# Regrouping the group-norm statistics batches and reordering the Vector and GpSimd prologue around them

A Trainium2 kernel in raw Bass, reviewed for correctness before it was run.

## The reference

~~~python
import numpy as np
import jax
import jax.numpy as jnp
def _softmax(x, axis=-1):
    return jax.nn.softmax(x, axis=axis)
def _gelu(x):
    return jax.nn.gelu(x, approximate=True)
def _silu(x):
    return jax.nn.silu(x)
def _sigmoid(x):
    return jax.nn.sigmoid(x)
def _layernorm(x, axis=-1, eps=1e-05):
    m = jnp.mean(x, axis=axis, keepdims=True)
    v = jnp.var(x, axis=axis, keepdims=True)
    return (x - m) / jnp.sqrt(v + eps)
def _scatter_add(tgt, idx, src, axis=0):
    return tgt.at[idx].add(src)
def _segment_sum(src, seg, n):
    return jax.ops.segment_sum(src, seg, n)
kernel_name = 'mk_conv_preact_d1_conv_nchw256_r2_446599'
def setup_inputs(seed: int=0):
    np.random.seed(seed)
    _w = jnp.asarray
    def _rec_inputs():
        import jax
        import jax.numpy as jnp
        _gk = jax.random.key(seed)
        x = 7.22e-05 + 1 * jax.random.normal(jax.random.fold_in(_gk, 1), (8, 128, 32, 32), jnp.float32)
        return x
    x = _rec_inputs()
    def _L0_conv_setup():
        import jax, jax.numpy as jnp
        import numpy as np
        from jax import lax
        B, C, H, W = (8, 128, 32, 32)
        def _conv1d(x, w, b):
            y = lax.conv_general_dilated(x, w, (1,), ((1, 1),), dimension_numbers=('NCH', 'OIH', 'NCH'))
            return y + b[None, :, None]
        def _gru_step(x, h, wih, whh):
            gi = x @ wih.T
            gh = h @ whh.T
            ir, iz, i_n = jnp.split(gi, 3, axis=-1)
            hr, hz, h_n = jnp.split(gh, 3, axis=-1)
            r = jax.nn.sigmoid(ir + hr)
            z = jax.nn.sigmoid(iz + hz)
            n = jnp.tanh(i_n + r * h_n)
            return (1.0 - z) * n + z * h
        def _direction(xs, wih, whh, cw, cb):
            T, b, c, L = xs.shape
            def step(h, xr):
                xi = xr.transpose(0, 2, 1).reshape(b * L, c)
                out = _gru_step(xi, h, wih, whh)
                ctx = out.reshape(b, L, c).transpose(0, 2, 1)
                h_new = jnp.tanh(_conv1d(ctx, cw, cb)).transpose(0, 2, 1).reshape(b * L, c)
                return (h_new, ctx)
            h0 = jnp.zeros((b * L, c), xs.dtype)
            _, ctxs = lax.scan(step, h0, xs)
            return ctxs
        key = jax.random.key(seed)
        ks = jax.random.split(key, 20)
        s = 1.0 / np.sqrt(C)
        d = {'x': jax.random.normal(ks[0], (B, C, H, W), jnp.float32)}
        names = ['d', 'u', 'l', 'r']
        for i, nm in enumerate(names):
            d[f'wih_{nm}'] = jax.random.normal(ks[1 + 4 * i], (3 * C, C), jnp.float32) * s
            d[f'whh_{nm}'] = jax.random.normal(ks[2 + 4 * i], (3 * C, C), jnp.float32) * s
            d[f'cw_{nm}'] = jax.random.normal(ks[3 + 4 * i], (C, C, 3), jnp.float32) * s
            d[f'cb_{nm}'] = jnp.zeros((C,), jnp.float32)
        d['w_comb'] = jax.random.normal(ks[17], (C, 4 * C), jnp.float32) * (1.0 / np.sqrt(4 * C))
        d['b_comb'] = jnp.zeros((C,), jnp.float32)
        return d
    _L0_conv_all = _L0_conv_setup()
    _L0_conv_in = {k: v for k, v in _L0_conv_all.items() if k in ('wih_d', 'whh_d', 'cw_d', 'cb_d', 'wih_u', 'whh_u', 'cw_u', 'cb_u', 'wih_l', 'whh_l', 'cw_l', 'cb_l', 'wih_r', 'whh_r', 'cw_r', 'cb_r', 'w_comb', 'b_comb')}
    del _L0_conv_all
    return {'x': x, 'L0_conv_wih_d': _L0_conv_in['wih_d'], 'L0_conv_whh_d': _L0_conv_in['whh_d'], 'L0_conv_cw_d': _L0_conv_in['cw_d'], 'L0_conv_cb_d': _L0_conv_in['cb_d'], 'L0_conv_wih_u': _L0_conv_in['wih_u'], 'L0_conv_whh_u': _L0_conv_in['whh_u'], 'L0_conv_cw_u': _L0_conv_in['cw_u'], 'L0_conv_cb_u': _L0_conv_in['cb_u'], 'L0_conv_wih_l': _L0_conv_in['wih_l'], 'L0_conv_whh_l': _L0_conv_in['whh_l'], 'L0_conv_cw_l': _L0_conv_in['cw_l'], 'L0_conv_cb_l': _L0_conv_in['cb_l'], 'L0_conv_wih_r': _L0_conv_in['wih_r'], 'L0_conv_whh_r': _L0_conv_in['whh_r'], 'L0_conv_cw_r': _L0_conv_in['cw_r'], 'L0_conv_cb_r': _L0_conv_in['cb_r'], 'L0_conv_w_comb': _L0_conv_in['w_comb'], 'L0_conv_b_comb': _L0_conv_in['b_comb']}
def reference(x, L0_conv_wih_d, L0_conv_whh_d, L0_conv_cw_d, L0_conv_cb_d, L0_conv_wih_u, L0_conv_whh_u, L0_conv_cw_u, L0_conv_cb_u, L0_conv_wih_l, L0_conv_whh_l, L0_conv_cw_l, L0_conv_cb_l, L0_conv_wih_r, L0_conv_whh_r, L0_conv_cw_r, L0_conv_cb_r, L0_conv_w_comb, L0_conv_b_comb):
    import jax
    import jax.numpy as jnp
    def _L0_conv_ref(x, wih_d, whh_d, cw_d, cb_d, wih_u, whh_u, cw_u, cb_u, wih_l, whh_l, cw_l, cb_l, wih_r, whh_r, cw_r, cb_r, w_comb, b_comb):
        import jax, jax.numpy as jnp
        import numpy as np
        from jax import lax
        B, C, H, W = (8, 128, 32, 32)
        def _conv1d(x, w, b):
            y = lax.conv_general_dilated(x, w, (1,), ((1, 1),), dimension_numbers=('NCH', 'OIH', 'NCH'))
            return y + b[None, :, None]
        def _gru_step(x, h, wih, whh):
            gi = x @ wih.T
            gh = h @ whh.T
            ir, iz, i_n = jnp.split(gi, 3, axis=-1)
            hr, hz, h_n = jnp.split(gh, 3, axis=-1)
            r = jax.nn.sigmoid(ir + hr)
            z = jax.nn.sigmoid(iz + hz)
            n = jnp.tanh(i_n + r * h_n)
            return (1.0 - z) * n + z * h
        def _direction(xs, wih, whh, cw, cb):
            T, b, c, L = xs.shape
            def step(h, xr):
                xi = xr.transpose(0, 2, 1).reshape(b * L, c)
                out = _gru_step(xi, h, wih, whh)
                ctx = out.reshape(b, L, c).transpose(0, 2, 1)
                h_new = jnp.tanh(_conv1d(ctx, cw, cb)).transpose(0, 2, 1).reshape(b * L, c)
                return (h_new, ctx)
            h0 = jnp.zeros((b * L, c), xs.dtype)
            _, ctxs = lax.scan(step, h0, xs)
            return ctxs
        b, c, h, w = x.shape
        xs_h = x.transpose(2, 0, 1, 3)
        ctx_above = _direction(xs_h, wih_d, whh_d, cw_d, cb_d).transpose(1, 2, 0, 3)
        ctx_below = _direction(xs_h[::-1], wih_u, whh_u, cw_u, cb_u)[::-1].transpose(1, 2, 0, 3)
        xs_w = x.transpose(3, 0, 1, 2)
        _unused_left = _direction(xs_w, wih_l, whh_l, cw_l, cb_l)
        ctx_left = _direction(xs_w[::-1], wih_r, whh_r, cw_r, cb_r)[::-1].transpose(1, 2, 3, 0)
        ctx_right = jnp.zeros_like(ctx_left)
        context_map = jnp.concatenate([ctx_above, ctx_below, ctx_left, ctx_right], axis=1)
        out = jnp.einsum('bchw,oc->bohw', context_map, w_comb) + b_comb[None, :, None, None]
        return out
    def _gn(v, G=32, eps=1e-05):
        B_, C_, H_, W_ = v.shape
        g = v.reshape(B_, G, C_ // G, H_, W_)
        m = jnp.mean(g, axis=(2, 3, 4), keepdims=True)
        s = jnp.var(g, axis=(2, 3, 4), keepdims=True)
        return ((g - m) / jnp.sqrt(s + eps)).reshape(v.shape)
    def _ln_c(v, eps=1e-06):
        m = jnp.mean(v, axis=1, keepdims=True)
        s = jnp.var(v, axis=1, keepdims=True)
        return (v - m) / jnp.sqrt(s + eps)
    def _ln_t(v, eps=1e-05):
        m = jnp.mean(v, axis=-1, keepdims=True)
        s = jnp.var(v, axis=-1, keepdims=True)
        return (v - m) / jnp.sqrt(s + eps)
    def _to_tokens(v):
        B_, C_, H_, W_ = v.shape
        return v.reshape(B_, C_, H_ * W_).transpose(0, 2, 1)
    def _from_tokens(t, like):
        B_, C_, H_, W_ = like.shape
        return t.transpose(0, 2, 1).reshape(B_, C_, H_, W_)
    x = x + _L0_conv_ref(_gn(x), L0_conv_wih_d, L0_conv_whh_d, L0_conv_cw_d, L0_conv_cb_d, L0_conv_wih_u, L0_conv_whh_u, L0_conv_cw_u, L0_conv_cb_u, L0_conv_wih_l, L0_conv_whh_l, L0_conv_cw_l, L0_conv_cb_l, L0_conv_wih_r, L0_conv_whh_r, L0_conv_cw_r, L0_conv_cb_r, L0_conv_w_comb, L0_conv_b_comb)
    return x
_drawn_inputs = setup_inputs
def setup_inputs(seed=0):
    import zlib
    import numpy as np
    out = dict(_drawn_inputs(seed))
    spreads = {'L0_conv_cb_d': (0.0, 0.1),
     'L0_conv_cb_u': (0.0, 0.272),
     'L0_conv_cb_l': (0.0, 0.1),
     'L0_conv_cb_r': (0.0, 0.1),
     'L0_conv_b_comb': (0.0, 0.1)}
    factors = {}
    for name, (base, spread) in spreads.items():
        noise = np.random.default_rng([zlib.crc32(name.encode()), seed]).standard_normal(out[name].shape)
        drawn = base * np.exp(spread * noise) if base else spread * noise
        out[name] = jnp.asarray(drawn.astype(out[name].dtype))
    for name, factor in factors.items():
        out[name] = (out[name] * factor).astype(out[name].dtype)
    return out
~~~

## The kernel before

This version passed the check below.

~~~python
import concourse.bass as bass
import concourse.mybir as mybir
B, C, H, W = 8, 128, 32, 32
GROUPS = 32
GROUP_C = C // GROUPS
LINE = W
STEPS = H
COLS = B * LINE
PAD = LINE + 2
SPACE = H * W
DIRS = 3
GATES = 3
TAPS = 3
DIR_BLOCKS = 2 * GATES + TAPS
BLOCKS = DIRS + DIRS * DIR_BLOCKS
SETS = 2 * DIRS + 1
EPS = 1e-5
ACT_SCALE = 512.0
W_TOP = 2.0 ** 14
LEAST_SUM = 2.0 ** -100
HI, LO = 0, 1
COMB = DIRS
OUT_COLS = 512
CHUNK_ROWS = OUT_COLS // W
CHUNKS_B = SPACE // OUT_COLS
RING = 4
BATCHES = ((0, 4), (4, 7), (7, 8))
def build(nc, x_d, w_d, bias_d, out_d):
    from contextlib import ExitStack
    f32, f16, i32 = mybir.dt.float32, mybir.dt.float16, mybir.dt.int32
    ALU, ACT, AX = mybir.AluOpType, mybir.ActivationFunctionType, mybir.AxisListType
    with ExitStack() as ctx:
        def sb(name, shape, dt):
            return ctx.enter_context(nc.sbuf_tensor(name, shape, dt))
        def sem(name):
            return ctx.enter_context(nc.semaphore(name))
        def per_dir(name):
            return [sem(f"{name}_{k}") for k in range(DIRS)]
        ctx_store = [sb(f"ctx_store_{k}", [C, 2, STEPS, B, PAD], f16) for k in range(DIRS)]
        x_rows = sb("x_rows", [C, 2, H, B, W], f16)
        x_col = sb("x_col", [C, 2, B, H], f16)
        x32 = sb("x32", [C, B, H, W], f32)
        w_parts = sb("w_parts", [C, 2, BLOCKS, C], f16)
        rz = [sb(f"rz_{k}", [C, 2, COLS], f32) for k in range(DIRS)]
        npre = [sb(f"npre_{k}", [C, COLS], f32) for k in range(DIRS)]
        nval = [sb(f"nval_{k}", [C, COLS], f32) for k in range(DIRS)]
        hval = [sb(f"hval_{k}", [C, COLS], f32) for k in range(DIRS)]
        context = [sb(f"context_{k}", [C, B, PAD], f32) for k in range(DIRS)]
        h_parts = [sb(f"h_parts_{k}", [C, 2, COLS], f16) for k in range(DIRS)]
        biases = sb("biases", [C, DIRS + 1], f32)
        abs_sum = sb("abs_sum", [C, SETS], f32)
        allsum = sb("allsum", [C, SETS], f32)
        pow2 = sb("pow2", [C, SETS], f32)
        w_scale = sb("w_scale", [C, SETS], f32)
        descale = sb("descale", [C, SETS], f32)
        first_sigmoid = sb("first_sigmoid", [C, 1], f32)
        group_avg = sb("group_avg", [C, C], f32)
        stats = sb("stats", [C, B, CHUNKS_B, 6], f32)
        meanvar = sb("meanvar", [C, B, 2], f32)
        gmean = sb("gmean", [C, B], f32)
        dev = sb("dev", [C, B], f32)
        gvar = sb("gvar", [C, B], f32)
        minus_half = sb("minus_half", [C, B], f32)
        inv_std = sb("inv_std", [C, B], f32)
        x_scale = sb("x_scale", [C, B], f32)
        x_shift = sb("x_shift", [C, B], f32)
        def two_images(k, part):
            lines = slice(STEPS // 2, STEPS) if k == 0 else slice(0, STEPS // 2)
            return ctx_store[k][:, part, lines, :, :].rearrange("p t b l -> p (t b l)")[:, 0:4 * SPACE] \
                .bitcast(f32).rearrange("p (i h w) -> p i h w", i=2, h=H)
        x_norm = [two_images(k, part)[:, i, :, :] for k in (0, 2) for part in range(2) for i in range(2)]
        w32 = ctx_store[1][:].rearrange("p a t b l -> p (a t b l)")[:, 0:2 * BLOCKS * C] \
            .bitcast(f32).rearrange("p (n c) -> p n c", n=BLOCKS)
        magnitudes = ctx_store[2][:].rearrange("p a t b l -> p (a t b l)")[:, 0:2 * BLOCKS * C] \
            .bitcast(f32).rearrange("p (n c) -> p n c", n=BLOCKS)
        y_sb = x_rows[:].rearrange("p a h b w -> p (a h b w)").bitcast(f32) \
            .rearrange("p (n s) -> p n s", n=B * CHUNKS_B)
        def bank(name):
            return ctx.enter_context(nc.psum_tensor(name, [C, 512], f32))
        rz_bank = [bank(f"rz_bank_{k}") for k in range(DIRS)]
        n_bank = [bank(f"n_bank_{k}") for k in range(DIRS)]
        conv_bank = [bank(f"conv_bank_{i}") for i in range(2)]
        y_bank = [rz_bank[0], n_bank[0], rz_bank[1], n_bank[1]]
        w_loaded = [sem(f"w_loaded_{k}") for k in range(DIRS + 1)]
        bias_loaded = sem("bias_loaded")
        x_loaded = [sem(f"x_loaded_{b}") for b in range(B)]
        pool_built = sem("pool_built")
        sides_zero = sem("sides_zero")
        stats_done = sem("stats_done")
        aggr_done = sem("aggr_done")
        mean_avg = sem("mean_avg")
        dve_chain = sem("dve_chain")
        spread_done = sem("spread_done")
        var_avg = sem("var_avg")
        var_eps = sem("var_eps")
        pow_done = sem("pow_done")
        x_factor = sem("x_factor")
        x_normed = sem("x_normed")
        x_normed_act = sem("x_normed_act")
        x_hi_done = sem("x_hi_done")
        x_lo_pool = sem("x_lo_pool")
        x_lo_dve = sem("x_lo_dve")
        rest_hi_done = sem("rest_hi_done")
        rest_lo_done = sem("rest_lo_done")
        x_col_done = sem("x_col_done")
        sum_done = sem("sum_done")
        allsum_done = sem("allsum_done")
        scale_done = sem("scale_done")
        w_scaled = sem("w_scaled")
        w_hi_done = sem("w_hi_done")
        w_lo_done = sem("w_lo_done")
        rz_ready = per_dir("rz_ready")
        n_ready = per_dir("n_ready")
        conv_ready = per_dir("conv_ready")
        sig_done = per_dir("sig_done")
        rh_done = per_dir("rh_done")
        npre_done = per_dir("npre_done")
        n_done = per_dir("n_done")
        zn_done = per_dir("zn_done")
        ctx_done = per_dir("ctx_done")
        ctx_hi_done = per_dir("ctx_hi_done")
        ctx_lo_done = per_dir("ctx_lo_done")
        h_done = per_dir("h_done")
        h_hi_done = per_dir("h_hi_done")
        h_lo_done = per_dir("h_lo_done")
        y_ready = sem("y_ready")
        x_biased = sem("x_biased")
        y_summed = sem("y_summed")
        y_stored = sem("y_stored")
        def line(k, step):
            return step if k == 0 else step * -1 + (STEPS - 1)
        def lagged(t, j, lag):
            return (j - lag) % DIRS, t + (j - lag) // DIRS
        def exists(step, last=STEPS - 1):
            return not isinstance(step, int) or 0 <= step <= last
        def is_first(step):
            return isinstance(step, int) and step == 0
        def blocks(eng, block):
            for t in (0, 1):
                for j in range(DIRS):
                    block(t, j)
            with eng.Fori(2, STEPS - 1) as t:
                for j in range(DIRS):
                    block(t, j)
            for t in (STEPS - 1, STEPS):
                for j in range(DIRS):
                    block(t, j)
        def ahead(eng, *operands):
            for x in operands:
                if isinstance(x, int):
                    continue
                if isinstance(x, bass.AP):
                    eng.lower_ap(x)
                else:
                    eng.compute_val(x)
        def context_lines(k, s, part):
            return ctx_store[k][:, part, line(k, s), :, :].rearrange("p b l -> p (b l)")
        def w_block(part, k, n):
            return w_parts[:, part, DIRS + k * DIR_BLOCKS + n, :]
        def gate_scale(k):
            return descale[:, k:k + 1]
        def residual(c):
            b, part = divmod(c, CHUNKS_B)
            return x32[:, b, part * CHUNK_ROWS:(part + 1) * CHUNK_ROWS, :].rearrange("p h w -> p (h w)")
        def conv_scale(k):
            return descale[:, DIRS + k:DIRS + k + 1]
        def edge_rows(ap):
            return ap.rearrange("p (g r) w -> p g r w", r=EDGE)[:, 0:H // EDGE:H // EDGE - 1, :, :]
        def last_columns(ap):
            return ap[:, EDGE:H - EDGE, W - LAST_COLS:W]
        def rest(ap):
            return ap[:, EDGE:H - EDGE, 0:W - LAST_COLS]
        block = ctx.enter_context(nc.Block())
        @block.sync
        def _(sp):
            for k in list(range(DIRS)) + [COMB]:
                lo, hi = (DIRS + k * DIR_BLOCKS, DIRS + (k + 1) * DIR_BLOCKS) if k != COMB else (0, DIRS)
                sp.dma_start(w32[:, lo:hi, :], w_d[:, lo * C:hi * C].rearrange("p (n c) -> p n c", c=C)) \
                    .then_inc(w_loaded[k], 16)
            for b in range(B):
                sp.dma_start(x32[:, b, :, :], x_d[b, :, :, :]).then_inc(x_loaded[b], 16)
            sp.dma_start(biases[:], bias_d).then_inc(bias_loaded, 16)
            for c in range(B * CHUNKS_B):
                b, part = divmod(c, CHUNKS_B)
                sp.wait_ge(y_summed, c + 1)
                sp.dma_start(out_d[b, :, part * CHUNK_ROWS:(part + 1) * CHUNK_ROWS, :]
                             .rearrange("c h w -> c (h w)"), y_sb[:, c, :]) \
                    .then_inc(y_stored, 16)
            sp.wait_ge(y_stored, 16 * B * CHUNKS_B)
        @block.gpsimd
        def _(pool):
            nc.gpsimd.memset(minus_half[:], -0.5)
            nc.gpsimd.memset(group_avg[:], 1.0 / GROUP_C).then_inc(pool_built, 1)
            groups = group_avg[:].rearrange("p (g c) -> p g c", g=GROUPS)
            pool.wait_ge(pool_built, 1)
            nc.gpsimd.affine_select(out=groups, in_=groups, compare_op=ALU.is_ge, fill=0.0, base=0,
                                    pattern=[[-GROUP_C, GROUPS], [0, GROUP_C]],
                                    channel_multiplier=1).then_inc(pool_built, 1)
            pool.wait_ge(pool_built, 2)
            nc.gpsimd.affine_select(out=groups, in_=groups, compare_op=ALU.is_ge, fill=0.0,
                                    base=GROUP_C - 1, pattern=[[GROUP_C, GROUPS], [0, GROUP_C]],
                                    channel_multiplier=-1).then_inc(pool_built, 1)
            for k in range(DIRS):
                nc.gpsimd.memset(context[k][:, :, 0:PAD:PAD - 1], 0.0).then_inc(sides_zero, 1)
            pool.wait_ge(sum_done, SETS)
            nc.gpsimd.partition_all_reduce(allsum[:], abs_sum[:], C, bass.bass_isa.ReduceOp.max) \
                .then_inc(allsum_done, 1)
            def inverse_deviation(n):
                first, end = BATCHES[n]
                pool.wait_ge(var_eps, n + 1)
                nc.gpsimd.tensor_tensor(out=inv_std[:, first:end], in0=gvar[:, first:end],
                                        in1=minus_half[:, first:end], op=ALU.pow).then_inc(pow_done, 1)
            def weights_lo(s):
                _, lo, hi = WEIGHT_SETS[s]
                pool.wait_ge(w_hi_done, s + 1)
                nc.gpsimd.tensor_tensor(out=w_parts[:, LO, lo:hi, :], in0=w32[:, lo:hi, :],
                                        in1=w_parts[:, HI, lo:hi, :], op=ALU.subtract) \
                    .then_inc(w_lo_done, 1)
            def image_lo(b, cells, hi_ready, value, done):
                pool.wait_ge(hi_ready, value)
                nc.gpsimd.tensor_tensor(out=cells(x_rows[:, LO, :, b, :]), in0=cells(x_norm[b]),
                                        in1=cells(x_rows[:, HI, :, b, :]), op=ALU.subtract).then_inc(done, 1)
            for s in range(4):
                weights_lo(s)
            inverse_deviation(0)
            for s in range(4, COMB_SET):
                weights_lo(s)
            inverse_deviation(1)
            for b in range(POOL_IMAGES):
                for cells in (edge_rows, last_columns):
                    image_lo(b, cells, x_hi_done, b + 1, x_lo_pool)
                if b == 0:
                    inverse_deviation(2)
            for b in range(B):
                if b < WHOLE_IMAGES:
                    image_lo(b, rest, x_hi_done, b + 1, rest_lo_done)
                else:
                    image_lo(b, rest, rest_hi_done, b - WHOLE_IMAGES + 1, rest_lo_done)
            weights_lo(COMB_SET)
        @block.scalar
        def _(act):
            act.wait_ge(pool_built, 1)
            nc.scalar.activation(first_sigmoid[:], minus_half[:, 0:1], ACT.Sigmoid)
            for k in range(DIRS + 1):
                act.wait_ge(w_loaded[k], 16)
                for n, lo, hi in WEIGHT_SETS[2 * k:2 * k + 2]:
                    nc.scalar.activation(magnitudes[:, lo:hi, :], w32[:, lo:hi, :], ACT.Abs,
                                         accum_out=abs_sum[:, n:n + 1]).then_inc(sum_done, 1)
            act.wait_ge(scale_done, 1)
            def scale_weights(s):
                n, lo, hi = WEIGHT_SETS[s]
                nc.scalar.activation(w32[:, lo:hi, :], w32[:, lo:hi, :], ACT.Copy,
                                     scale=w_scale[:, n:n + 1]).then_inc(w_scaled, 1)
            def weights_hi(s):
                _, lo, hi = WEIGHT_SETS[s]
                act.wait_ge(w_scaled, s + 1)
                nc.scalar.activation(w_parts[:, HI, lo:hi, :], w32[:, lo:hi, :], ACT.Copy) \
                    .then_inc(w_hi_done, 1)
            def normalise(b):
                act.wait_ge(x_factor, 1)
                nc.scalar.activation(x_norm[b], x32[:, b, :, :], ACT.Identity,
                                     bias=x_shift[:, b:b + 1], scale=x_scale[:, b:b + 1]) \
                    .then_inc(x_normed_act, 1)
            def image_hi(b):
                if b < ACT_IMAGES:
                    act.wait_ge(x_normed_act, b + 1)
                else:
                    act.wait_ge(x_normed, b - ACT_IMAGES + 1)
                if b < WHOLE_IMAGES:
                    nc.scalar.activation(x_rows[:, HI, :, b, :], x_norm[b], ACT.Copy).then_inc(x_hi_done, 1)
                else:
                    nc.scalar.activation(edge_rows(x_rows[:, HI, :, b, :]), edge_rows(x_norm[b]), ACT.Copy)
                    nc.scalar.activation(last_columns(x_rows[:, HI, :, b, :]), last_columns(x_norm[b]),
                                         ACT.Copy).then_inc(x_hi_done, 1)
            scale_weights(0)
            for s in range(COMB_SET):
                if s + 1 < COMB_SET:
                    scale_weights(s + 1)
                else:
                    normalise(0)
                weights_hi(s)
            for b in range(B):
                if b + 1 < ACT_IMAGES:
                    normalise(b + 1)
                image_hi(b)
            act.wait_ge(bias_loaded, 16)
            act.wait_ge(x_lo_pool, 2 * POOL_IMAGES)
            act.wait_ge(x_lo_dve, 2 * (B - POOL_IMAGES))
            act.wait_ge(sides_zero, DIRS)
            def column(s):
                nc.scalar.activation(x_col[:], x_rows[:, :, :, :, line(2, s)].rearrange("p a h b -> p a b h"),
                                     ACT.Copy).then_inc(x_col_done, 1)
            def gates(k, s):
                act.wait_ge(rz_ready[k], s + 1)
                nc.scalar.activation(rz[k][:].rearrange("p g c -> p (g c)"), rz_bank[k][:],
                                     ACT.Sigmoid, scale=gate_scale(k)).then_inc(sig_done[k], 1)
            def new_value(k, s):
                if is_first(s):
                    act.wait_ge(n_ready[k], 1)
                    nc.scalar.activation(nval[k][:], n_bank[k][:, 0:COLS], ACT.Tanh,
                                         scale=gate_scale(k)).then_inc(n_done[k], 1)
                else:
                    act.wait_ge(npre_done[k], s)
                    nc.scalar.activation(nval[k][:], npre[k][:], ACT.Tanh).then_inc(n_done[k], 1)
            def hidden(k, s):
                act.wait_ge(conv_ready[k], s + 1)
                nc.scalar.activation(hval[k][:], conv_bank[k % 2][:, 0:COLS], ACT.Tanh,
                                     bias=biases[:, k:k + 1], scale=conv_scale(k)).then_inc(h_done[k], 1)
            def context_hi(k, s):
                act.wait_ge(ctx_done[k], s + 1)
                nc.scalar.activation(context_lines(k, s, HI), context[k][:].rearrange("p b l -> p (b l)"),
                                     ACT.Copy, scale=ACT_SCALE).then_inc(ctx_hi_done[k], 1)
            def hidden_hi(k, s):
                act.wait_ge(h_done[k], s + 1)
                nc.scalar.activation(h_parts[k][:, HI, :], hval[k][:], ACT.Copy, scale=ACT_SCALE) \
                    .then_inc(h_hi_done[k], 1)
            def steps(t, j):
                now, nxt, before = lagged(t, j, 0), lagged(t, j, -1), lagged(t, j, 1)
                starting = is_first(t)
                if exists(now[1]):
                    ahead(act, now[1], now[1] + 1, line(*now) * (B * PAD))
                    new_value(*now)
                if exists(before[1], STEPS - 2) and not starting:
                    hidden(*before)
                if exists(nxt[1]):
                    gates(*nxt)
                if exists(now[1]):
                    context_hi(*now)
                if exists(before[1], STEPS - 2):
                    if starting:
                        hidden(*before)
                    hidden_hi(*before)
                if j == DIRS - 1 and exists(t + 1):
                    if isinstance(t, int) and t == 1:
                        act.wait_ge(w_lo_done, SETS)
                        act.wait_ge(rest_lo_done, B)
                    column(t + 1)
            column(0)
            scale_weights(COMB_SET)
            weights_hi(COMB_SET)
            gates(0, 0)
            blocks(act, steps)
            for c in range(B * CHUNKS_B):
                nc.scalar.activation(residual(c), residual(c), ACT.Identity,
                                     bias=biases[:, DIRS:DIRS + 1]).then_inc(x_biased, 1)
        @block.vector
        def _(dve):
            chained = [0]
            def chain(instruction):
                chained[0] += 1
                instruction.then_inc(dve_chain, 1)
                dve.wait_ge(dve_chain, chained[0])
            def image_stats(b):
                dve.wait_ge(x_loaded[b], 16)
                for i in range(CHUNKS_B):
                    rows = slice(i * CHUNK_ROWS, (i + 1) * CHUNK_ROWS)
                    nc.vector.bn_stats(out=stats[:, b, i, :],
                                       in_=x32[:, b, rows, :].rearrange("p h w -> p (h w)")) \
                        .then_inc(stats_done, 1)
                dve.wait_ge(stats_done, CHUNKS_B * (b + 1))
                nc.vector.bn_aggr(out=meanvar[:, b, :], in_=stats[:, b, :, :].rearrange("p i s -> p (i s)")) \
                    .then_inc(aggr_done, 1)
            def spread(n):
                ims = slice(*BATCHES[n])
                dve.wait_ge(mean_avg, n + 1)
                chain(nc.vector.tensor_copy(gmean[:, ims], conv_bank[0][:, ims]))
                chain(nc.vector.tensor_tensor(out=dev[:, ims], in0=meanvar[:, ims, 0], in1=gmean[:, ims],
                                              op=ALU.subtract))
                chain(nc.vector.tensor_tensor(out=dev[:, ims], in0=dev[:, ims], in1=dev[:, ims], op=ALU.mult))
                nc.vector.tensor_tensor(out=dev[:, ims], in0=dev[:, ims], in1=meanvar[:, ims, 1],
                                        op=ALU.add).then_inc(spread_done, 1)
            def variance(n):
                first, end = BATCHES[n]
                dve.wait_ge(var_avg, n + 1)
                nc.vector.tensor_scalar(gvar[:, first:end], conv_bank[0][:, B + first:B + end], EPS, None,
                                        ALU.add).then_inc(var_eps, 1)
            def factor(n):
                ims = slice(*BATCHES[n])
                dve.wait_ge(pow_done, n + 1)
                chain(nc.vector.tensor_scalar(x_scale[:, ims], inv_std[:, ims], ACT_SCALE, None, ALU.mult))
            def normalise(b):
                nc.vector.tensor_scalar(x_norm[b].rearrange("p h w -> p (h w)"),
                                        x32[:, b, :, :].rearrange("p h w -> p (h w)"),
                                        gmean[:, b:b + 1], x_scale[:, b:b + 1],
                                        ALU.subtract, ALU.mult).then_inc(x_normed, 1)
            def x_lo(b):
                dve.wait_ge(x_hi_done, b + 1)
                for cells in (edge_rows, last_columns):
                    nc.vector.tensor_tensor(out=cells(x_rows[:, LO, :, b, :]), in0=cells(x_norm[b]),
                                            in1=cells(x_rows[:, HI, :, b, :]),
                                            op=ALU.subtract).then_inc(x_lo_dve, 1)
            def weight_scales():
                dve.wait_ge(allsum_done, 1)
                chain(nc.vector.tensor_scalar(allsum[:], allsum[:], LEAST_SUM, None, ALU.max))
                chain(nc.vector.tensor_scalar(pow2[:].bitcast(i32), allsum[:].bitcast(i32), 0x7F800000, None,
                                              ALU.bitwise_and))
                chain(nc.vector.tensor_scalar(descale[:], pow2[:], 1.0 / (W_TOP * ACT_SCALE), None, ALU.mult))
                chain(nc.vector.reciprocal(w_scale[:], pow2[:]))
                nc.vector.tensor_scalar(w_scale[:], w_scale[:], W_TOP, None, ALU.mult).then_inc(scale_done, 1)
            image_stats(0)
            weight_scales()
            for b in range(1, 4):
                image_stats(b)
            spread(0)
            image_stats(4)
            variance(0)
            image_stats(5)
            factor(0)
            nc.vector.scalar_tensor_tensor(x_shift[:, 0:ACT_IMAGES], gmean[:, 0:ACT_IMAGES], -1.0,
                                           x_scale[:, 0:ACT_IMAGES], ALU.mult, ALU.mult).then_inc(x_factor, 1)
            image_stats(6)
            spread(1)
            normalise(3)
            variance(1)
            image_stats(7)
            spread(2)
            factor(1)
            normalise(4)
            variance(2)
            normalise(5)
            normalise(6)
            factor(2)
            normalise(7)
            for b in range(POOL_IMAGES, B):
                x_lo(b)
            for b in range(WHOLE_IMAGES, B):
                nc.vector.tensor_copy(rest(x_rows[:, HI, :, b, :]), rest(x_norm[b])).then_inc(rest_hi_done, 1)
            def lines(ap):
                return ap.rearrange("p (b l) -> p b l", b=B)
            def blend(k, s):
                zh, z = rz[k][:, 0, :], rz[k][:, 1, :]
                dve.wait_ge(n_done[k], s + 1)
                if is_first(s):
                    dve.wait_ge(sig_done[k], 1)
                nc.vector.scalar_tensor_tensor(nval[k][:], z, 1.0, nval[k][:], ALU.subtract,
                                               ALU.mult).then_inc(zn_done[k], 1)
                dve.wait_ge(zn_done[k], s + 1)
                if is_first(s):
                    nc.vector.tensor_scalar(context[k][:, :, 1:1 + LINE], lines(nval[k][:]), -1.0, None,
                                            ALU.mult).then_inc(ctx_done[k], 1)
                else:
                    nc.vector.tensor_tensor(out=context[k][:, :, 1:1 + LINE], in0=lines(zh),
                                            in1=lines(nval[k][:]), op=ALU.subtract).then_inc(ctx_done[k], 1)
            def reset_hidden(k, s):
                dve.wait_ge(sig_done[k], s + 1)
                dve.wait_ge(n_ready[k], s + 1)
                nc.vector.scalar_tensor_tensor(npre[k][:], n_bank[k][:, COLS:2 * COLS], gate_scale(k),
                                               rz[k][:, 0, :], ALU.mult, ALU.mult).then_inc(rh_done[k], 1)
            def context_lo(k, s):
                dve.wait_ge(ctx_hi_done[k], s + 1)
                nc.vector.scalar_tensor_tensor(
                    context_lines(k, s, LO), context[k][:].rearrange("p b l -> p (b l)"), ACT_SCALE,
                    context_lines(k, s, HI), ALU.mult, ALU.subtract).then_inc(ctx_lo_done[k], 1)
            def tanh_argument(k, s):
                dve.wait_ge(rh_done[k], s)
                nc.vector.scalar_tensor_tensor(npre[k][:], n_bank[k][:, 0:COLS], gate_scale(k),
                                               npre[k][:], ALU.mult, ALU.add).then_inc(npre_done[k], 1)
            def hidden_lo(k, s):
                dve.wait_ge(h_hi_done[k], s + 1)
                nc.vector.scalar_tensor_tensor(h_parts[k][:, LO, :], hval[k][:], ACT_SCALE,
                                               h_parts[k][:, HI, :], ALU.mult,
                                               ALU.subtract).then_inc(h_lo_done[k], 1)
            def z_times_h(k):
                nc.vector.tensor_tensor(out=rz[k][:, 0, :], in0=rz[k][:, 1, :], in1=hval[k][:], op=ALU.mult)
            def steps(t, j):
                now, nxt, before = lagged(t, j, 0), lagged(t, j, -1), lagged(t, j, 1)
                if exists(now[1]):
                    ahead(dve, now[1] + 1, context_lines(*now, HI), context_lines(*now, LO))
                    blend(*now)
                if exists(nxt[1]) and not is_first(nxt[1]):
                    reset_hidden(*nxt)
                if exists(now[1]):
                    context_lo(*now)
                if exists(nxt[1]) and not is_first(nxt[1]):
                    tanh_argument(*nxt)
                if exists(before[1], STEPS - 2):
                    hidden_lo(*before)
                if exists(nxt[1]) and not is_first(nxt[1]):
                    z_times_h(nxt[0])
            dve.wait_ge(sides_zero, DIRS)
            blocks(dve, steps)
            for c in range(B * CHUNKS_B):
                dve.wait_ge(x_biased, c + 1)
                dve.wait_ge(y_ready, c + 1)
                nc.vector.scalar_tensor_tensor(y_sb[:, c, :], y_bank[c % RING][:],
                                               descale[:, 2 * DIRS:2 * DIRS + 1], residual(c),
                                               ALU.mult, ALU.add).then_inc(y_summed, 1)
        @block.tensor
        def _(pe):
            pe.wait_ge(pool_built, 3)
            for n, (first, end) in enumerate(BATCHES):
                pe.wait_ge(aggr_done, end)
                nc.tensor.matmul(conv_bank[0][:, first:end], group_avg[:], meanvar[:, first:end, 0],
                                 start=True, stop=True).then_inc(mean_avg, 1)
                pe.wait_ge(spread_done, n + 1)
                nc.tensor.matmul(conv_bank[0][:, B + first:B + end], group_avg[:], dev[:, first:end],
                                 start=True, stop=True).then_inc(var_avg, 1)
            def passes(out, k, n, parts, hi_or_lo, start=False, stop=False):
                last = nc.tensor.matmul(out, w_block(HI, k, n), parts(hi_or_lo), start=start,
                                        stop=stop and hi_or_lo == LO, skip_group_check=True)
                if hi_or_lo == HI:
                    last = nc.tensor.matmul(out, w_block(LO, k, n), parts(HI), start=False, stop=False,
                                            skip_group_check=True)
                return last
            def input_products(k, s):
                first = is_first(s)
                def x_parts(part):
                    store = x_col if k == 2 else x_rows[:, :, line(k, s), :, :]
                    return store[:, part, :, :].rearrange("p b l -> p (b l)")
                ahead(pe, s, x_parts(HI), x_parts(LO))
                if k == 2:
                    pe.wait_ge(x_col_done, s + 1)
                if not first:
                    pe.wait_ge(sig_done[k], s)
                for gate in range(2):
                    out = rz_bank[k][:, gate * COLS:(gate + 1) * COLS]
                    passes(out, k, gate, x_parts, HI, start=gate == 0)
                    last = passes(out, k, gate, x_parts, LO, stop=first and gate == 1)
                if first:
                    last.then_inc(rz_ready[k], 1)
                elif isinstance(s, int) and s == 1:
                    pe.wait_ge(n_done[k], 1)
                else:
                    pe.wait_ge(npre_done[k], s - 1)
                passes(n_bank[k][:, 0:COLS], k, 2, x_parts, HI, start=True)
                last = passes(n_bank[k][:, 0:COLS], k, 2, x_parts, LO, stop=first)
                if first:
                    last.then_inc(n_ready[k], 1)
            def hidden_products(k, s):
                def parts(part):
                    return h_parts[k][:, part, :]
                pe.wait_ge(h_hi_done[k], s)
                for gate in range(2):
                    passes(rz_bank[k][:, gate * COLS:(gate + 1) * COLS], k, GATES + gate, parts, HI)
                pe.wait_ge(h_lo_done[k], s)
                for gate in range(2):
                    last = passes(rz_bank[k][:, gate * COLS:(gate + 1) * COLS], k, GATES + gate, parts, LO,
                                  stop=gate == 1)
                last.then_inc(rz_ready[k], 1)
                passes(n_bank[k][:, COLS:2 * COLS], k, GATES + 2, parts, HI)
                passes(n_bank[k][:, COLS:2 * COLS], k, GATES + 2, parts, LO, stop=True) \
                    .then_inc(n_ready[k], 1)
            def convolution(k, s):
                out = conv_bank[k % 2][:, 0:COLS].rearrange("p (b l) -> p b l", b=B)
                def tap_lines(part, tap):
                    return ctx_store[k][:, part, line(k, s), :, tap:tap + LINE]
                ahead(pe, s + 1, *(tap_lines(part, tap) for part in (HI, LO) for tap in range(TAPS)))
                pe.wait_ge(ctx_hi_done[k], s + 1)
                if k == 2:
                    pe.wait_ge(h_done[0], s + 1)
                elif not is_first(s):
                    pe.wait_ge(h_done[1 if k == 1 else 2], s)
                for part in (HI, LO):
                    if part == LO:
                        pe.wait_ge(ctx_lo_done[k], s + 1)
                    for tap in range(TAPS):
                        last = passes(out, k, 2 * GATES + tap,
                                      lambda p: tap_lines(p, tap), part, start=part == HI and tap == 0, stop=tap == TAPS - 1)
                last.then_inc(conv_ready[k], 1)
            def chunk_part(c, k):
                b, part = divmod(c, CHUNKS_B)
                rows = slice(part * CHUNK_ROWS, (part + 1) * CHUNK_ROWS)
                out = y_bank[c % RING][:].rearrange("p (h w) -> p h w", h=CHUNK_ROWS)
                def ctx_part(p):
                    if k == 2:
                        cells = slice(1 + part * CHUNK_ROWS, 1 + (part + 1) * CHUNK_ROWS)
                        return ctx_store[2][:, p, :, b, cells].rearrange("p w h -> p h w")
                    return ctx_store[k][:, p, rows, b, 1:1 + LINE]
                nc.tensor.matmul(out, w_parts[:, HI, k, :], ctx_part(HI), start=k == 0, stop=False,
                                 skip_group_check=True)
                nc.tensor.matmul(out, w_parts[:, LO, k, :], ctx_part(HI), start=False, stop=False,
                                 skip_group_check=True)
                return nc.tensor.matmul(out, w_parts[:, HI, k, :], ctx_part(LO), start=False, stop=k == DIRS - 1,
                                        skip_group_check=True)
            def steps(t, j):
                k, s = lagged(t, j, 2)
                if exists(s, STEPS - 2):
                    convolution(k, s)
                if j == 2 and isinstance(t, int) and t == STEPS - 1:
                    pe.wait_ge(w_lo_done, SETS)
                    pe.wait_ge(npre_done[0], STEPS - 1)
                    pe.wait_ge(ctx_lo_done[0], STEPS)
                    for c in (0, 1):
                        chunk_part(c, 0)
                k, s = lagged(t, j, 0)
                if exists(s) and not is_first(s):
                    hidden_products(k, s)
                if isinstance(t, int) and (t, j) == (1, 2):
                    pe.wait_ge(rest_lo_done, B)
                k, s = lagged(t, j, -1)
                if exists(s):
                    input_products(k, s)
            pe.wait_ge(w_lo_done, COMB_SET)
            pe.wait_ge(x_lo_dve, 2)
            for _ in range(WARM_PRODUCTS):
                nc.tensor.matmul(rz_bank[2][:], w_block(HI, 0, 0),
                                 w_parts[:, HI, DIRS:DIRS + OUT_COLS // C, :].rearrange("p n c -> p (n c)"),
                                 start=True, stop=True, skip_group_check=True)
            pe.wait_ge(x_lo_pool, 2 * POOL_IMAGES)
            pe.wait_ge(x_lo_dve, 2 * (B - POOL_IMAGES))
            pe.wait_ge(var_eps, len(BATCHES))
            input_products(0, 0)
            blocks(pe, steps)
            for c in (2, 3):
                pe.wait_ge(npre_done[1], STEPS - 1)
                chunk_part(c, 0)
            pe.wait_ge(ctx_lo_done[1], STEPS)
            for c in range(RING):
                chunk_part(c, 1)
            pe.wait_ge(ctx_lo_done[2], STEPS)
            for c in range(RING):
                chunk_part(c, 2).then_inc(y_ready, 1)
            for c in range(RING, B * CHUNKS_B):
                pe.wait_ge(y_summed, c - RING + 1)
                for k in range(DIRS):
                    last = chunk_part(c, k)
                last.then_inc(y_ready, 1)
def _weight_sets():
    sets = []
    for k in range(DIRS):
        first = DIRS + k * DIR_BLOCKS
        conv = first + 2 * GATES
        sets += [(k, first, conv), (DIRS + k, conv, first + DIR_BLOCKS)]
    return sets + [(2 * DIRS, 0, DIRS)]
WEIGHT_SETS = _weight_sets()
COMB_SET = SETS - 1
WARM_PRODUCTS = 8
EDGE = 4
LAST_COLS = 2
WHOLE_IMAGES = 6
ACT_IMAGES = 3
POOL_IMAGES = 3
def kernel(**inputs):
    import numpy as np
    import concourse.bacc as bacc
    from concourse.bass_utils import run_bass_kernel_spmd
    blocks = [np.asarray(inputs["L0_conv_w_comb"]).T.reshape(DIRS + 1, C, C)[:DIRS]
              .transpose(1, 0, 2).reshape(C, DIRS * C)]
    for d in ("d", "u", "r"):
        blocks.append(np.asarray(inputs[f"L0_conv_wih_{d}"]).T)
        blocks.append(np.asarray(inputs[f"L0_conv_whh_{d}"]).T)
        blocks.append(np.asarray(inputs[f"L0_conv_cw_{d}"]).transpose(1, 2, 0).reshape(C, TAPS * C))
    arrays = {
        "x": np.ascontiguousarray(inputs["x"]),
        "weights": np.ascontiguousarray(np.concatenate(blocks, axis=1)),
        "biases": np.ascontiguousarray(np.stack(
            [np.asarray(inputs[n]) for n in ("L0_conv_cb_d", "L0_conv_cb_u", "L0_conv_cb_r", "L0_conv_b_comb")],
            axis=1)),
    }
    nc = bacc.Bacc("TRN2", target_bir_lowering=False, num_devices=1)
    aps = [nc.dram_tensor(f"{n}_dram", a.shape, mybir.dt.from_np(a.dtype), kind="ExternalInput").ap()
           for n, a in arrays.items()]
    out = nc.dram_tensor("out_dram", (B, C, H, W), mybir.dt.float32, kind="ExternalOutput").ap()
    build(nc, *aps, out)
    return run_bass_kernel_spmd(nc, [{f"{n}_dram": a for n, a in arrays.items()}], core_ids=[0]).results[0]["out_dram"]
~~~

## The change

The change shortens the prologue that normalises the eight images before the recurrent scan. The first statistics batch now covers three images instead of four, so the factors for the three ScalarE-normalised images are ready sooner. The Vector and GpSimd programs are re-sequenced to match: statistics, spread, variance and factor steps interleave to hide the TensorE and GpSimd round trips. The low-part subtractions are regrouped around the three inverse-deviation steps.

~~~diff
--- before.py
+++ after.py
@@ -23,9 +23,9 @@
 OUT_COLS = 512
 CHUNK_ROWS = OUT_COLS // W
 CHUNKS_B = SPACE // OUT_COLS
 RING = 4
-BATCHES = ((0, 4), (4, 7), (7, 8))
+BATCHES = ((0, 3), (3, 7), (7, 8))
 def build(nc, x_d, w_d, bias_d, out_d):
     from contextlib import ExitStack
     f32, f16, i32 = mybir.dt.float32, mybir.dt.float16, mybir.dt.int32
     ALU, ACT, AX = mybir.AluOpType, mybir.ActivationFunctionType, mybir.AxisListType
@@ -219,19 +219,23 @@
             def image_lo(b, cells, hi_ready, value, done):
                 pool.wait_ge(hi_ready, value)
                 nc.gpsimd.tensor_tensor(out=cells(x_rows[:, LO, :, b, :]), in0=cells(x_norm[b]),
                                         in1=cells(x_rows[:, HI, :, b, :]), op=ALU.subtract).then_inc(done, 1)
-            for s in range(4):
-                weights_lo(s)
-            inverse_deviation(0)
-            for s in range(4, COMB_SET):
-                weights_lo(s)
-            inverse_deviation(1)
-            for b in range(POOL_IMAGES):
+            def image_early(b):
                 for cells in (edge_rows, last_columns):
                     image_lo(b, cells, x_hi_done, b + 1, x_lo_pool)
-                if b == 0:
-                    inverse_deviation(2)
+            weights_lo(0)
+            weights_lo(1)
+            inverse_deviation(0)
+            weights_lo(2)
+            weights_lo(3)
+            weights_lo(4)
+            weights_lo(5)
+            inverse_deviation(1)
+            image_early(0)
+            inverse_deviation(2)
+            image_early(1)
+            image_early(2)
             for b in range(B):
                 if b < WHOLE_IMAGES:
                     image_lo(b, rest, x_hi_done, b + 1, rest_lo_done)
                 else:
@@ -398,32 +402,36 @@
                 chain(nc.vector.reciprocal(w_scale[:], pow2[:]))
                 nc.vector.tensor_scalar(w_scale[:], w_scale[:], W_TOP, None, ALU.mult).then_inc(scale_done, 1)
             image_stats(0)
             weight_scales()
-            for b in range(1, 4):
-                image_stats(b)
+            image_stats(1)
+            image_stats(2)
             spread(0)
+            image_stats(3)
+            variance(0)
             image_stats(4)
-            variance(0)
-            image_stats(5)
             factor(0)
             nc.vector.scalar_tensor_tensor(x_shift[:, 0:ACT_IMAGES], gmean[:, 0:ACT_IMAGES], -1.0,
                                            x_scale[:, 0:ACT_IMAGES], ALU.mult, ALU.mult).then_inc(x_factor, 1)
+            image_stats(5)
             image_stats(6)
             spread(1)
-            normalise(3)
+            image_stats(7)
             variance(1)
-            image_stats(7)
             spread(2)
             factor(1)
+            normalise(3)
+            variance(2)
             normalise(4)
-            variance(2)
             normalise(5)
             normalise(6)
             factor(2)
             normalise(7)
-            for b in range(POOL_IMAGES, B):
-                x_lo(b)
+            x_lo(3)
+            x_lo(4)
+            x_lo(5)
+            x_lo(6)
+            x_lo(7)
             for b in range(WHOLE_IMAGES, B):
                 nc.vector.tensor_copy(rest(x_rows[:, HI, :, b, :]), rest(x_norm[b])).then_inc(rest_hi_done, 1)
             def lines(ap):
                 return ap.rearrange("p (b l) -> p b l", b=B)
~~~

## The check

The check is the build for the chip, then a run in the instruction-level simulator with its race detector on. The run must end, and the outputs must be finite and agree with the reference within bounds. The ways it can end:

A. it passes
B. a data race: two accesses to the same memory (SBUF, PSUM or DRAM) that nothing orders, a PSUM bank conflict among them
C. a semaphore race: a wait that different increments can meet, or an increment or clear that is not ordered with a wait and can change what the wait sees
D. deadlock or hang: instructions wait on each other for ever, whether the build finds the cycle, the simulator stops, or the run times out
E. NaN or inf turns up in an output or on the way
F. wrong values: finite, but they differ from the reference by more than the check allows
G. a read of memory that was never written or still holds another tile's data, or an access out of bounds
H. the build refuses the kernel: no space, an operand or instruction that the hardware rules do not allow, or a check of the builder such as low-precision accumulation
I. the chip stops the program with an error

## The review, before the run

The scan, the convolutions and the output stage are unchanged. The risk lies in the statistics prologue, where TensorE and Vector share `conv_bank[0]`, and TensorE, Vector and GpSimd share several small tiles.

**Counts and deadlock.** `image_stats` still runs in order 0 to 7, so `aggr_done` reaches 3, 7 and 8 as `BATCHES` needs.
- `factor(0)` needs `pow_done` 1. GpSimd gives it after `weights_lo(1)`, which needs only `w_hi_done` 2, and ScalarE reaches that before `normalise(0)` waits on `x_factor`.
- `factor(1)` needs `inverse_deviation(1)`, behind `weights_lo(5)` and `w_hi_done` 6. That follows `x_factor`, which Vector has already given.
- `inverse_deviation(2)` sits after `image_early(0)`, which needs ScalarE's image 0. `variance(2)` needs neither.
- `x_lo_pool` still totals 6, `x_lo_dve` 10 and `w_lo_done` 7.

No cycle was found.

**Values.** Image 3 moved to batch 1, and `normalise(3)` moved behind `factor(1)`. Images 4 to 6 also follow `factor(1)`, and image 7 follows `factor(2)`. `x_shift[:, 0:ACT_IMAGES]` needs images 0 to 2, exactly batch 0. `x_normed` still counts images 3 to 7 in order.

**SBUF.** `meanvar`, `dev`, `gvar`, `inv_std` and `x_scale` are touched in disjoint column ranges per batch. Dependent Vector operations are chained or go through another engine's semaphore. `x_norm[4]` and `x_norm[5]` overlay `magnitudes`, but `allsum_done` orders those writes as before.

**PSUM bank `conv_bank[0]`.** All means (columns 0–7) and all variances (columns 8–15) share this one 2 KiB bank on all 128 partitions. TensorE does, per batch: wait `aggr_done >= end`, write the means, wait `spread_done >= n + 1`, write the variances. Nothing in that loop waits for `variance(n)` to have read the bank; TensorE waits on `var_eps` only after the loop. Protection therefore depends on Vector's order: `variance(n)` must precede the `image_stats` that completes batch n+1.

- Batch 0 against batch 1: `variance(0)` now stands after `image_stats(3)` and before `image_stats(4)`. TensorE's next mean write needs `aggr_done` 7, from `image_stats(6)`. Ordered.
- Batch 1 against batch 2: the old order was `variance(1)` then `image_stats(7)`, so `aggr_done` 8 implied the read was over. The new order is `spread(1)`, `image_stats(7)`, `variance(1)`. After `spread_done` 2, TensorE writes columns 11–14, raises `var_avg` to 2 and waits for `aggr_done` 8. The last `bn_aggr` raises it.
  - TensorE is then free to run the batch 2 mean matmul into `conv_bank[0][:, 7:8]`.
  - Vector goes straight to `variance(1)`, whose `var_avg` wait is normally already met, and reads `conv_bank[0][:, 11:15]`.
  - Both are released by the same event, and no semaphore orders them.
- Batch 2: `spread(2)` follows `variance(1)`, so the last variance write is ordered. `variance(2)` is protected by `pe.wait_ge(var_eps, len(BATCHES))` before any convolution.

The columns are disjoint, and `start=True` clears written-bits rather than data, so the bytes might well come out right. That does not make the pair legal. The Trainium skill's PSUM page says that a TensorE write and a VectorE read of one bank and quadrant at the same time collide even at disjoint columns. It also says guards must go by bank and quadrant, not by address. Elsewhere the kernel respects this, for example with `pe.wait_ge(npre_done[k], s - 1)` before `n_bank` is rewritten.

The place that deserves least trust is `variance(1)` after `image_stats(7)`. Putting it back before that call, or having TensorE wait for `var_eps >= n` before each later mean matmul, would close the gap.

Chances: A 7%, B 87%, C 1%, D 1%, E 1%, F 1%, G 1%, H 0.5%, I 0.5%.

Forecast: B

## The result

The version failed with a data race.

~~~text
PsumBankConflict: PSUM bank conflict (core 0): PE WRITE(conv_bank_0) and the earlier DVE READ(conv_bank_0) both use PSUM bank 6, partitions 0-31, and nothing orders them: the earlier instruction is DVE instruction #41 and engine PE is only synchronized with DVE instructions through #40. Two engines may not access one 2048-byte PSUM bank within the same 32-partition quadrant at the same time, reads included and whether or not their bytes overlap (here partitions 0-127 on DVE and 0-127 on PE): the bank is one single-ported RAM per partition and the hardware does not arbitrate. On trn2 the NEFF runs to completion and NRT reports TRAINIUM_NC_ERROR_TYPE_PSUM_COLLISION (NRT_EXEC_COMPLETED_WITH_ERR, code 1004), a colliding read can return corrupted data and a colliding Activation or DVE write is mostly dropped; measured for every pairing of a PE write, an Activation read or write and a DVE read or write in one block, clean across quadrants and across banks. Order the two with a semaphore wait, or put them on different banks. (neuron-cc's scheduler fences such pairs, in a pass concourse does not run; Tile serializes the accesses to each PSUM bank.)
Prior Instruction I-466 : DVE TensorScalarPtr wait:S[var_avg]>=2 out=[dt.float32@gvar_set+3:[[8, 128], [1, 4]]] in=[dt.float32@conv_bank_0_set+11:[[512, 128], [1, 4]], 0.00001] op0=AluOpType.add reverse0=False op1=AluOpType.bypass reverse1=False apply_transpose=False is_tensor_scalar_addr=False is_scalar_tensor_tensor=False is_tensor_tensor_scan=False negate_second_output=False  update:S[var_eps]++1
Current Instruction I-756 :  PE Matmult wait:S[aggr_done]>=8 out=[dt.float32@conv_bank_0_set+7:[[512, 128], [1, 1]]] in=[dt.float32@meanvar_set+14:[[16, 128], [2, 1]], dt.float32@group_avg_set:[[128, 128], [1, 128]]] start_tensor_calc=True stop_tensor_calc=True tile_size=(128, 128) tile_position=(0, 0)  update:S[mean_avg]++1
~~~

## The repair

A later version passed the same check. Against the failing version:

~~~diff
--- before.py
+++ after.py
@@ -81,6 +81,7 @@
         n_bank = [bank(f"n_bank_{k}") for k in range(DIRS)]
         conv_bank = [bank(f"conv_bank_{i}") for i in range(2)]
         y_bank = [rz_bank[0], n_bank[0], rz_bank[1], n_bank[1]]
+        avg_bank = [conv_bank[0], conv_bank[1], n_bank[2]]
         w_loaded = [sem(f"w_loaded_{k}") for k in range(DIRS + 1)]
         bias_loaded = sem("bias_loaded")
         x_loaded = [sem(f"x_loaded_{b}") for b in range(B)]
@@ -367,7 +368,7 @@
             def spread(n):
                 ims = slice(*BATCHES[n])
                 dve.wait_ge(mean_avg, n + 1)
-                chain(nc.vector.tensor_copy(gmean[:, ims], conv_bank[0][:, ims]))
+                chain(nc.vector.tensor_copy(gmean[:, ims], avg_bank[n][:, ims]))
                 chain(nc.vector.tensor_tensor(out=dev[:, ims], in0=meanvar[:, ims, 0], in1=gmean[:, ims],
                                               op=ALU.subtract))
                 chain(nc.vector.tensor_tensor(out=dev[:, ims], in0=dev[:, ims], in1=dev[:, ims], op=ALU.mult))
@@ -376,7 +377,7 @@
             def variance(n):
                 first, end = BATCHES[n]
                 dve.wait_ge(var_avg, n + 1)
-                nc.vector.tensor_scalar(gvar[:, first:end], conv_bank[0][:, B + first:B + end], EPS, None,
+                nc.vector.tensor_scalar(gvar[:, first:end], avg_bank[n][:, B + first:B + end], EPS, None,
                                         ALU.add).then_inc(var_eps, 1)
             def factor(n):
                 ims = slice(*BATCHES[n])
@@ -498,10 +499,10 @@
             pe.wait_ge(pool_built, 3)
             for n, (first, end) in enumerate(BATCHES):
                 pe.wait_ge(aggr_done, end)
-                nc.tensor.matmul(conv_bank[0][:, first:end], group_avg[:], meanvar[:, first:end, 0],
+                nc.tensor.matmul(avg_bank[n][:, first:end], group_avg[:], meanvar[:, first:end, 0],
                                  start=True, stop=True).then_inc(mean_avg, 1)
                 pe.wait_ge(spread_done, n + 1)
-                nc.tensor.matmul(conv_bank[0][:, B + first:B + end], group_avg[:], dev[:, first:end],
+                nc.tensor.matmul(avg_bank[n][:, B + first:B + end], group_avg[:], dev[:, first:end],
                                  start=True, stop=True).then_inc(var_avg, 1)
             def passes(out, k, n, parts, hi_or_lo, start=False, stop=False):
                 last = nc.tensor.matmul(out, w_block(HI, k, n), parts(hi_or_lo), start=start,
~~~

## Which parts matter

Each of these was run through the same check:

- only the part of the repair at lines 84 to 84 (from `w_loaded = [sem(f"w_loaded_{k}") for k in range(DIRS + 1)]`) of the failing version: failed with a data race, as before
- the repair without its part at lines 370 to 370 (from `chain(nc.vector.tensor_copy(gmean[:, ims], conv_bank[0][:, ims]))`) of the failing version: read memory that it had not written, or went out of bounds ("RuntimeError: Attempt to read data for psum tensor conv_bank_0 (id: 7) accessed memory that's uninitialized")
- the repair without its part at lines 379 to 379 (from `nc.vector.tensor_scalar(gvar[:, first:end], conv_bank[0][:, B + first:`) of the failing version: read memory that it had not written, or went out of bounds ("RuntimeError: Attempt to read data for psum tensor conv_bank_0 (id: 7) accessed memory that's uninitialized")
- the repair without its part at lines 501 to 504 (from `nc.tensor.matmul(conv_bank[0][:, first:end], group_avg[:], meanvar[:, `) of the failing version: read memory that it had not written, or went out of bounds ("RuntimeError: Attempt to read data for psum tensor conv_bank_1 (id: 8) accessed memory that's uninitialized")

## Why

**The fault.** The cause is the new place of `variance(1)` in the Vector program. The failing version has `spread(1)`, `image_stats(7)`, `variance(1)`, where the passing version had `variance(1)` before `image_stats(7)`. All three batches use `conv_bank[0]` for both means and variances.

The TensorE loop has two waits per batch, `pe.wait_ge(aggr_done, end)` and `pe.wait_ge(spread_done, n + 1)`. Neither is a wait on `var_eps`, which marks the Vector read of the variances as done. The wait on `var_eps` comes only after the loop and the warm products.

**Order of events.**
1. `spread(1)` raises `spread_done` to 2. TensorE writes the batch 1 variances into columns 11–14 and raises `var_avg` to 2.
2. TensorE goes to batch 2 and waits for `aggr_done` 8.
3. Vector runs `image_stats(7)`, whose `bn_aggr` raises `aggr_done` to 8. TensorE may now write column 7.
4. Vector issues `variance(1)`, which reads columns 11–14 of the same bank. Nothing orders steps 3's write and 4's read.

**The message's numbers.** Counting Vector instructions gives the same pair.
- `image_stats` is three instructions, `weight_scales` five and `spread` four.
- The running count is 3, 8 (scales), 14 (images 1, 2), 18 (`spread(0)`), 21 (image 3), 22 (`variance(0)`), 25 (image 4), 26 (`factor(0)`), 27 (`x_shift`), 33 (images 5, 6), 37 (`spread(1)`), 40 (image 7).
- `variance(1)` is number 41.

The tool names DVE instruction #41 as the earlier access and says PE is synchronised only through #40, the last `bn_aggr`. The read is at `conv_bank_0_set+11`, four columns. The write is at `+7`, one column, waiting on `S[aggr_done]>=8`.

**What removes it.** `avg_bank = [conv_bank[0], conv_bank[1], n_bank[2]]` together with the four changed operands gives each batch its own bank.
- Batch 2's mean write then goes to `n_bank[2]`, which `variance(1)` does not read.
- Inside a batch, the mean read is chained before `spread_done`, and the variance write follows that semaphore.
- The products of the scan reuse these banks only after `pe.wait_ge(var_eps, len(BATCHES))`. The warm products before it use `rz_bank[2]`.

The conflict itself is gone, so this is a cure and the check is not merely silenced.

**What the part runs show.** The list alone changes nothing: it failed with the same race. Leaving out either Vector operand change makes Vector read `conv_bank_0` where it was never written; by the code, batch 1's results are then in `conv_bank[1]`. Leaving out the TensorE change makes Vector read `conv_bank_1` unwritten. The reads and writes must therefore move together.

**What has nothing to do with it.** The third batch is `(7, 8)` in both versions, and the second ends at 7 in both. The new first boundary, the GpSimd reordering and the unrolled `x_lo` calls do not create the pair named; the new boundary only widens its read from columns 12–14 to 11–14.

**Not settled.** No run shows either smaller repair: `variance(1)` put back before `image_stats(7)`, or a TensorE wait on `var_eps` ahead of each later mean matmul (both not run). By the code, two alternating banks would also do, since `variance(0)` precedes image 6's `bn_aggr` (not run).

## On a chip

Yes, if the two accesses overlap: the Trainium skill's PSUM page says the hardware does not arbitrate, a read colliding with a TensorE write can return wrong data, and the run ends with status 1004, even at disjoint columns of one bank and quadrant. Here that could spoil `gvar` for images 3 to 6. Both accesses are released by nearly the same event, but no chip run shows whether they would meet in time.

## The review in hindsight

The review was right in both the letter and the place. The deciding step was to ask what stops TensorE from writing the bank again. It found that "Nothing in that loop waits for `variance(n)` to have read the bank", then checked each batch boundary against the new Vector order. The pair it gave, a read of `conv_bank[0][:, 11:15]` against a write of `conv_bank[0][:, 7:8]`, is the pair in the tool's message.

It also did not let the disjoint columns close the question, and judged the pair by bank and quadrant. Its two proposed repairs follow from the code, but neither was run; the repair that passed uses separate banks.

## What to carry to other kernels

When instructions are reordered in one engine's program, look for buffers protected only by that program order: the semaphore increment of a later instruction may have implied that an earlier read was over. For each PSUM write that reuses a bank, find the wait that proves every other engine's last access to that bank has finished, and judge by bank and quadrant, not by columns. If results move to separate banks, move every write and read together; here each of the three partial moves that were run ended in a read of unwritten memory.
